# A change to a kernel

A Trainium2 kernel in raw Bass. Each change is traced through the code before it is run; then its result is given, and at the end why.

## The inputs

From the reference program:

~~~python
kernel_name = 'mk_gnn_preln_d4_gnn_r32_9c6296'
~~~

The reference program's inputs, by name, type and shape:

~~~text
x: float32 [3125, 128]
src: int32 [50000]
dst: int32 [50000]
edge_attr_16: float32 [50000, 16]
edge_attr_4: float32 [50000, 4]
edge_attr_8: float32 [50000, 8]
node_type_4: int32 [3125]
L1_gnn_W1: float32 [160, 128]
L1_gnn_b1: float32 [128]
L1_gnn_W2: float32 [128, 128]
L1_gnn_b2: float32 [128]
L2_gnn_W_l: float32 [128, 128]
L2_gnn_b_l: float32 [128]
L2_gnn_W_r: float32 [128, 128]
L2_gnn_b_r: float32 [128]
L2_gnn_att: float32 [4, 32]
L2_gnn_bias: float32 [128]
L3_gnn_W_up_s: float32 [32, 32]
L3_gnn_W_up_v: float32 [32, 32]
L3_gnn_W_r1: float32 [8, 8]
L3_gnn_W_r2: float32 [8, 128]
L3_gnn_W_dn_s: float32 [64, 64]
L3_gnn_W_dn_v: float32 [64, 32]
L3_gnn_W_sk_s: float32 [4, 32, 64]
L3_gnn_W_sk_v: float32 [4, 32, 32]
~~~

## The kernel

This version passes the check below. Parts that the changes do not touch are left out, as marked.

~~~python
from contextlib import ExitStack
import concourse.bass as bass
from concourse import mybir
F32 = mybir.dt.float32
BF16 = mybir.dt.bfloat16
I32 = mybir.dt.int32
F32R = mybir.dt.float32r
ALU = mybir.AluOpType
ACT = mybir.ActivationFunctionType
AX = mybir.AxisListType.X
P = 128
NODES, D = 3125, 128
EDGES = 50000
NBLK = -(-NODES // P)
NPAD = NBLK * P
NT = -(-EDGES // P)
NV = NT + NBLK - 1
VB = 5
NB = NV // VB
DEPTH = 3
SB = 4
NS = -(-NV // SB)
CHUNKS = 5
CB = NBLK // CHUNKS
PEEL = 5
LAST = ((NB - 1) % DEPTH, (NB - 1) // DEPTH)
VG = -(-NV // P)
# ... lines 28 to 33 stand in the diff
ROWS = 18 + 4 + 8
SH, RAD = 18, 22
FULL = 74
FIRST = 5
BIG = 1.0e30
LN_EPS = 1e-5
INV_SQRT3 = 0.5773502691896258
MSG = 256
SUM_SCALE = 16.0 ** -0.5 * 8.0 ** -0.5 * 64.0 ** -0.5 * 32.0 ** 0.5
# ... lines 43 to 48 stand in the diff
SPAN = 32
SLOTS = SUBS + -(-NT // SPAN) - 1
OVER = SLOTS - SUBS
SBLK = -(-SLOTS // PER_BLK)
# ... lines 53 to 57 left out
KEYS = NBLK * SUBW
BANKS = 8
ROOM_BIT = 3 * AV
HOTS = 20
RING = 3
ABLK = NBLK * P
HW = D + 2
SA = 17
GRP = 7
NSRC = 448
# ... lines 68 to 78 left out
def gnn_program(nc, x, edge_ids, last_dst, edge_attrs, species, w1a, w1b, b1, w2, row_params, wlr, wup,
                wr1, wr2, wdn_a, wdn_b, wsk, out):
    ctx = ExitStack()
    with ctx:
# ... lines 83 to 92 left out
        radial_rows = dram("radial_rows", [VG * P, 8 * P])
# ... lines 94 to 96 left out
        X = sb("X", [P, NBLK, D])
# ... lines 98 to 104 left out
        HB = place("HB", [P, NBLK * HW])
        H = HB[:, 0:NBLK * D].rearrange("p (b d) -> p b d", b=NBLK)
        HT_AT = NV * 8 + NPAD + 136
        RX = place("RX", [P, HT_AT + 2 * NV * HEADS + 80])
# ... lines 109 to 111 left out
        SCR = place("SCR", [P, 7688])
        AT = place("AT", [P, ROWS, NV + 1])
        EI = place("EI", [P, 5, VW])
# ... lines 115 to 119 left out
        dst_rows = place("dst_rows", [P, VG, 3, P])
        invalid_neg = place("invalid_neg", [P, VG, P])
        begins = place("begins", [P, 4 * NT + 600])
# ... lines 123 to 126 left out
        src_idx = sb("src_idx", [P, NV + 1], I32)
        block_words = sb("block_words", [1, NB], I32)
# ... lines 129 to 133 left out
        zeros_b = sb("zeros_b", [P, KEYS], BF16)
# ... lines 135 to 137 left out
        small = sb("small", [P, 8, NBLK])
# ... lines 139 to 141 left out
        node_max = sb("node_max", [P, NBLK, HEADS])
# ... lines 143 to 145 left out
        tvi = sb("tvi", [P, VG], I32)
        vrow = sb("vrow", [4, P], I32)
        rowi = begins[0:1, 0:2 * NT + 600].bitcast(I32)
# ... lines 149 to 160 left out
        def view(t, offset, dims, parts=P, dt=None):
            t, at = t if isinstance(t, tuple) else (t, 0)
            width = 1
            for n in t.shape[1:]:
                width *= n
            return bass.AP(t, offset + at, [[width, parts]] + [list(d) for d in dims])
# ... lines 167 to 171 left out
        H0 = view(HB, 0, [[HW, NBLK], [1, HW]])
        HIGH0_AT = 2 * VB * NSRC
# ... lines 174 to 186 left out
        def exact(at, dims, parts=P):
            tensor, offset = at
            name = [n for n, u in (("HB", HB), ("RX", RX), ("SCR", SCR), ("AT", AT), ("EI", EI), ("G", G), ("begins", begins)) if u is tensor][0]
            return bass.AP(ALL_R, SIZES[name][0] + offset, [[ALL_W, parts]] + [list(d) for d in dims])
        def both(p, c, w):
            first, second = (high(p, c), low(p, c)) if p else (low(p, c), high(p, c))
# ... lines 193 to 222 left out
        def banks(pair):
            return view(PS, pair % (BANKS // 2) * 1024, [[512, 2], [1, KEYS]])
        STEPS = []
        holds, used = [None] * RING, [-1] * RING
        for i in range(LAYERS):
            nodes = list(range(NBLK)) if i % 2 else list(range(NBLK - 1, -1, -1))
            for b in list(range(NBLK, SBLK)) + nodes:
                n = len(STEPS)
                fetch, last = 0, -1
# ... lines 232 to 245 left out
        BATCH_OF = [list(range(NB * (n - FIRST) // SPREAD, NB * (n + 1 - FIRST) // SPREAD)) if FIRST <= n < FULL else [] for n in range(N_STEP)]
        assert sum(BATCH_OF, []) == list(range(NB))
        XR = view(RX, 0, [[D, NBLK], [1, D]])
        XL_AT = NV * 8 + 8
        XL = view(RX, XL_AT, [[D, NBLK], [1, D]])
        ACC = view(RX, 0, [[MSG, NBLK], [1, MSG]])
        HTF = view(HT, 0, [[1, NPAD]])
        MS_AT = NV * HEADS
        hid = view(RX, 0, [[1, NPAD]])
        bias2 = rows_s[:, 0:D]
        att = rows_s[:, D:2 * D]
# ... lines 257 to 263 stand in the diff
        FILLS = attr_fills(range(2)) + [(g, j) for g in range(VG) for j in range(2)] + attr_fills(range(2, VG))
        KINDS_AT, KINDS_END, N_FILL = 10, 10 + 2 * VG, 7 * VG
        LAST_ATTRS = N_FILL - 5
        def of_kind(f):
            return KINDS_AT <= f < KINDS_END
        def nth(f):
            return f - KINDS_AT if of_kind(f) else f if f < KINDS_AT else f - 2 * VG
# ... lines 271 to 405 left out
        def s(name):
            if name not in S:
                S[name] = sem(name)
            return S[name]
# ... lines 410 to 431 left out
        def _(sp):
            sp.dma_start(rowi[:, 0:NT], last_dst).then_inc(s("last_loaded"), 16)
            sp.wait_ge(s("constants_made"), 1)
            sp.dma_start(X[:, 0:NBLK - 1, :], x[0:(NBLK - 1) * P, :].rearrange("(b p) d -> p b d", p=P)).then_inc(s("x_loaded"), 16)
            sp.dma_start(X[0:NODES - (NBLK - 1) * P, NBLK - 1, :], x[(NBLK - 1) * P:NODES, :]).then_inc(s("x_loaded"), 16)
            sp.wait_ge(s("blocks_turned"), 1)
# ... lines 438 to 454 stand in the diff
            for b in range(SBLK):
                copied = sp.value_load(store_words[0:1, b:b + 1], min_val=PER_BLK // 2, max_val=SLOTS // 2) if b < NBLK else SLOTS // 2
                sp.wait_ge(s("pair_copied"), copied)
# ... lines 458 to 463 left out
            for n, (i, b, slot, fetch, last) in enumerate(STEPS):
# ... lines 465 to 467 left out
                if fetch:
                    sp.wait_ge(s("block_summed"), last + 1)
                    m = NBLK * ROWS_OF[b]
                    sp.dma_start(exact((RX, slot * ABLK), [[1, m]]).bitcast(F32), adjacency[b][:, 0:m]).then_inc(s(f"block_moved{slot}"), 16)
            SP_HIDDEN = RG // 2 + DEPTH + 2
            sp.wait_ge(s("attrs_summed"), NB)
            sp.dma_start(view(AT, SPECIES_AT + NPAD + SPECIES * OUTW, [[1, VW]], 1).bitcast(I32),
                         block_of_visit.rearrange("g v -> (g v)").rearrange("(o n) -> o n", o=1)).then_inc(s("blocks_in"), 16)
            for i in range(2):
                src = XL
                for c in range(CHUNKS):
                    sp.wait_ge(s("table_ready"), CHUNKS * i + c + 1)
                    sp.dma_start(tables[i][c * CB * P:(c + 1) * CB * P, :].rearrange("(b p) d -> p b d", p=P),
                                 src[:, c * CB:(c + 1) * CB]).then_inc(s("table_written"), 16)
                if i == 0:
                    sp.wait_ge(s("attrs_summed"), NB)
                    sp.dma_start(view(AT, SKIP_AT, [[1, SPECIES * OUTW]]), wsk).then_inc(s("species_loaded"), 16)
                    sp.dma_start(radial, radial_rows.rearrange("v (a e) -> (v a) e", e=P)[0:RG * P, :].rearrange("(g p) e -> p g e", p=P)).then_inc(s("radial_loaded"), 16)
# ... lines 486 to 499 left out
                if i == 1:
                    def load_hidden(k, p, m):
                        if late(k, DEPTH):
                            sp.wait_ge(s("conv_weights_made"), k - DEPTH + 1)
                        sp.dma_start(bc(SCR, CH_AT + p * P, [[1, P]], 8 * VB),
                                     radial_hidden[bass.ds(k * 8 * VB, 8 * VB), :]).then_inc(s(f"hidden_back{p}"), 16)
                    batches(sp, load_hidden)
            for piece_no, (b0, b1) in enumerate(END_PARTS):
                b1 = min(b1, NBLK - 1)
                sp.wait_ge(s("result_ready"), piece_no + 1)
                sp.dma_start(out[b0 * P:b1 * P, :].rearrange("(b p) d -> p b d", p=P), X[:, b0:b1, :]).then_inc(s("out_written"), 16)
            sp.dma_start(out[(NBLK - 1) * P:NODES, :], X[0:NODES - (NBLK - 1) * P, NBLK - 1, :]).then_inc(s("out_written"), 16)
# ... lines 512 to 514 left out
        def _(pool):
            pool.memset(X[:, NBLK - 1, :], 0.0).then_inc(s("constants_made"), 1)
            pool.iota(iota_i[:], pattern=[[1, P]], base=0, channel_multiplier=0).then_inc(s("constants_made"), 1)
            pool.iota(tvi[:], pattern=[[P, VG]], base=0, channel_multiplier=1).then_inc(s("constants_made"), 1)
            pool.iota(stvi[:], pattern=[[P, GA]], base=0, channel_multiplier=1).then_inc(s("constants_made"), 1)
            pool.iota(rowi[:, NT:2 * NT], pattern=[[1, NT]], base=0, channel_multiplier=0).then_inc(s("constants_made"), 1)
            pool.memset(ident[:], 0.0).then_inc(s("constants_made"), 1)
            pool.memset(ones_row[:], 1.0).then_inc(s("constants_made"), 1)
            pool.memset(AT[:, 16:17, :], 1.0).then_inc(s("constants_made"), 1)
            pool.iota(iota_h[:, 0:NSRC], pattern=[[1, NSRC]], base=1, channel_multiplier=0).then_inc(s("constants_made"), 1)
            pool.iota(iota_h[:, NSRC:NSRC + P], pattern=[[1, P]], base=0, channel_multiplier=0).then_inc(s("constants_made"), 1)
            pool.memset(zeros_b[:], 0.0).then_inc(s("constants_made"), 1)
# ... lines 527 to 532 stand in the diff
                pool.indirect_dma_start(built_ids(g), None, edge_ids, at).then_inc(s("built_ids_in"), 16)
            pool.wait_ge(s("tiles_found"), 1)
            for g in range(VG):
                at = bass.IndirectOffsetOnAxis(ap=tvi[:, g:g + 1], axis=0)
# ... lines 537 to 554 stand in the diff
            pool.wait_ge(s("block_summed"), FIRST)
            for k in range(NB):
                if k >= FETCH_RING:
                    pool.wait_ge(s("attrs_summed"), k - FETCH_RING + 1)
                at = view(EI, 2 * VW + VB * k + 3, [[1, 1]]).bitcast(I32)
                pool.indirect_dma_start(hot_fetched(k).bitcast(F32), None, group_table, bass.IndirectOffsetOnAxis(ap=at, axis=0)).then_inc(s(f"rows_gathered{k % FETCH_RING}"), 16)
            pool.wait_ge(s("table_written"), written(1))
            for k in range(NS):
# ... lines 563 to 568 left out
                for q in range(SIZE[k]):
                    v = SB * k + q
                    pool.indirect_dma_start(score_rows(k)[:, q], None, tables[0],
                                            bass.IndirectOffsetOnAxis(ap=src_idx[:, v:v + 1], axis=0)).then_inc(s(gathered(k)), 16)
            pool.wait_ge(s("species_loaded"), 32)
            pool.tensor_copy(view(AT, SPECIES_AT, [[1, NPAD]]), view(AT, SPECIES_AT, [[1, NPAD]]).bitcast(I32)).then_inc(s("species_ready"), 1)
            for i, name in ((1, "conv"),):
                pool.wait_ge(s("table_written"), written(i + 1))
                def gather(k, p, m):
                    if late(k, DEPTH):
                        pool.wait_ge(s("messages_ready"), k - DEPTH + 1)
                    for q in range(VB):
                        pool.indirect_dma_start(G[:, p, q, :], None, tables[i],
                                                bass.IndirectOffsetOnAxis(ap=src_idx[:, VB * k + q:VB * k + q + 1], axis=0)
# ... lines 583 to 585 left out
        def _(act):
            load_all(act)
            def deviation(n):
# ... lines 589 to 600 stand in the diff
                for f in range(first, last):
                    act.wait_ge(s("fill_turned"), f + 1)
                    dst, src = fill_copy(f)
                    act.copy(dst, src).then_inc(s("fill_copied_act"), 1)
            act.wait_ge(s("constants_made"), 11)
            copy_fills(0, KINDS_AT)
            for g in range(GA):
                w = min(P, NVA + 1 - g * P)
# ... lines 609 to 621 stand in the diff
                act.copy(view(SCR, g * 512, [[1, w]], 32), PS[0:32, 4 + g % 2, 0:w]).then_inc(s("mt_ready"), 1)
            def copy_picked(g):
                act.wait_ge(s("mt_ready"), 7 + g)
                act.wait_ge(s("src_means_picked"), g + 2)
                act.copy(view(SCR, g * NSRC, [[1, NSRC]], 16), PS[0:16, 6 + g % 2, 0:NSRC]).then_inc(s("mt_ready"), 1)
            def dst_hot(k):
# ... lines 628 to 630 left out
                act.copy(attr_parts(p)[:, :, 0:16], view(AT, VB * k, [[1, VB], [NV + 1, 16]]))
                for q in range(VB):
                    ins = act.activation(OHD(p)[:, q], iota[:], ACT.Abs, bias=view(EI, 3 * VW + VB * k + q, [[1, 1]]), scale=-1.0)
# ... lines 634 to 637 left out
                act.activation(OHD(p), OHD(p), ACT.Relu, bias=1.0, scale=-1.0).then_inc(s("dst_hot"), 1)
            def copy_low(n):
# ... lines 640 to 644 left out
                act.copy(low_sums[0:ROWS_OF[b], n % 2, 0:w], PS[0:ROWS_OF[b], n % 2, 0:w]).then_inc(s("low_copied"), 1)
            def select_over(n):
# ... lines 647 to 650 left out
                for j in range(OBLK):
                    tile = view(sel_tile(OBLK * u + j), 0, [[1, P]])
                    act.activation(tile, iota[:], ACT.Abs, bias=node_of_row[:, j, b:b + 1], scale=-1.0).then_inc(s("sel_made"), 1)
                    act.wait_ge(s("sel_made"), 2 * (OBLK * u + j) + 1)
                    act.activation(exact(sel_tile(OBLK * u + j), [[1, P]]), tile, ACT.Relu, bias=1.0, scale=-1.0).then_inc(s("sel_made"), 1)
            act.wait_ge(s("near_stored"), 16 * VG)
            for j in range(SLOTS // 2):
                word = act.value_load(pair_words[0:1, j:j + 1], min_val=0, max_val=(RING * PER_BLK + OVER) << 16)
                act.wait_ge(s("visit_built"), (word & 1023) + 1)
# ... lines 660 to 662 left out
                for q in range(2):
                    to = wide(((word >> (10 + 6 * q)) & 63) << 4, SUBW)
                    ins = act.copy(to, view(PS, (2 * j + q) % BANKS * 512, [[SUBW, NBLK], [1, SUBW]]))
                ins.then_inc(s("pair_copied"), 1)
# ... lines 667 to 672 stand in the diff
                    if STEPS[n + 1][1] < NBLK:
                        select_over(n + 1)
                    if n + 1 == FIRST:
# ... lines 676 to 689 left out
            for g in range(7):
                w = min(4, NBLK - 4 * g) * P
                act.wait_ge(s("hidden_made"), g + 1)
                act.activation(hid[:, g * 512:g * 512 + w], PS[:, 2 + g % 5, 0:w], ACT.Identity, bias=b1_s[:, 0:1]).then_inc(s("hidden_biased"), 1)
            norm_part(2)
            def sum_one_hot(j):
# ... lines 696 to 710 left out
                act.activation(hot, hot, ACT.Relu, bias=1.0, scale=-1.0).then_inc(s("sum_hot"), 1)
            act.wait_ge(s("sum_words_made"), 1)
            for k in range(N_STEPS):
                if 1 <= k <= RG // 2:
                    act.wait_ge(s("hidden_pre_made"), k)
                    act.activation(view(SCR, RADIAL_AT + (k - 1) * 256, [[1, 256]]), PS[:, 5, 0:256], ACT.Silu,
                                   scale=8.0 ** -0.5).then_inc(s("radial_hidden_ready"), 1)
# ... lines 718 to 730 left out
            for half, (b0, b1) in enumerate(HALVES):
                act.wait_ge(s("elu_arg"), half + 1)
                act.activation(XR[:, b0:b1, :], H[:, b0:b1, :], ACT.Relu, scale=-1.0).then_inc(s("elu_exp"), 1)
                act.wait_ge(s("elu_exp"), 2 * half + 1)
                act.activation(XR[:, b0:b1, :], XR[:, b0:b1, :], ACT.Exp, scale=-1.0).then_inc(s("elu_exp"), 1)
            norm_part(3)
            for g in range(1, 7, 2):
                act.wait_ge(s("up_made"), g + 1)
                act.activation(view(RX, XL_AT + g * 512, [[1, 4 * P]]), PS[:, g, :], ACT.Copy, scale=32.0 ** -0.5).then_inc(s("up_copied_act"), 1)
# ... lines 740 to 742 left out
            def weights_and_hot(k, p):
                act.wait_ge(s("conv_weights_made"), k + 1)
                act.copy(bc(SCR, W_AT + p * VB * P, [[1, VB * P]]), bc(PS, 5 * 512, [[1, VB * P]])).then_inc(s("conv_weights"), 1)
# ... lines 746 to 751 left out
                if k % SKIP_STEP == 1 and 0 <= b < NBLK:
                    act.wait_ge(s("skip_made"), b + 1)
                    act.activation(skip_sum(b), PS[:, 7, 0:OUTW], ACT.Copy, scale=0.5 * 32.0 ** -0.5).then_inc(s("skip_copied"), 1)
                act.wait_ge(s("conv_distance"), k + 1)
                oh = OH[:, p].rearrange("p a b -> p (a b)")
                act.activation(oh, oh, ACT.Relu, bias=1.0, scale=-1.0).then_inc(s("conv_hot"), 1)
# ... lines 758 to 764 left out
            for b in range(NBLK):
# ... lines 766 to 768 left out
                act.activation(view(SCR, AC_AT + (b % 4) * 256, [[1, 256]]), PS[:, b % 4, 0:256], ACT.Copy, scale=SUM_SCALE).then_inc(s("final_copied"), 1)
# ... lines 770 to 774 left out
        def _(dve):
            steps = [0]
            def done(ins):
                steps[0] += 1
                ins.then_inc(s("dve_step"), 1)
                dve.wait_ge(s("dve_step"), steps[0])
            def mark(ins):
                steps[0] += 1
                ins.then_inc(s("dve_step"), 1)
                return steps[0]
# ... lines 785 to 794 stand in the diff
                    done(ins)
                for b in range(NBLK):
# ... lines 797 to 809 stand in the diff
                    w = min(4, NBLK - 4 * g) * P
                    dve.wait_ge(s("h_turned"), 7 * n + g + 1)
                    dve.tensor_copy(HTF[:, g * 512:g * 512 + w], PS[:, turn_bank(n, g), 0:w]).then_inc(s("ht_ready"), 1)
# ... lines 813 to 816 left out
            dve.tensor_copy(tv[:, 0, :], tvi[:])
            done(dve.tensor_scalar(stv[:, 5, 0:VG].bitcast(I32), tvi[:], 4, None, ALU.arith_shift_right))
            done(dve.tensor_copy(stv[:, 5, 0:VG], stv[:, 5, 0:VG].bitcast(I32)))
            dve.tensor_copy(bv[:], stvi[:])
            done(dve.tensor_copy(rowf[:, NT:2 * NT], rowi[:, NT:2 * NT]))
# ... lines 822 to 866 left out
            dve.tensor_scalar(stv[:, 2, 0:2], stv[:, 2, 0:2], float(NVA), None, ALU.min).then_inc(s("merge_found"), 1)
# ... lines 868 to 872 left out
            dve.tensor_copy(tvi[:], tv[:, 2, :]).then_inc(s("tiles_found"), 1)
            done(dve.tensor_tensor(tv[:, 3, :], tv[:, 0, :], tv[:, 2, :], ALU.subtract))
            done(dve.tensor_scalar(tv[:, 4, :], tv[:, 3, :], float(NBLK - 1), None, ALU.min))
            dve.tensor_scalar(tv[:, 5, :], tv[:, 4, :], -float(P), None, ALU.mult).then_inc(s("blocks_ready"), 1)
# ... lines 877 to 889 left out
            dve.memset(small[:, 7, :], 0.0).then_inc(s("words_made"), 1)
# ... lines 891 to 899 left out
            ids_of = lambda i: view(RX, IDS_AT + i * P, [[3 * P, GA], [1, P]]).bitcast(I32)
# ... lines 901 to 905 left out
            done(dve.tensor_tensor(key_word(0).bitcast(I32), key_word(0).bitcast(I32), key_word(1).bitcast(I32), ALU.bitwise_or))
            dve.tensor_scalar(key_word(1).bitcast(I32), ids_of(0), P - 1, None, ALU.bitwise_and)
            dve.tensor_copy(key_word(2), key_word(2).bitcast(I32))
            done(dve.tensor_scalar(key_word(0), key_word(0).bitcast(I32), 1.0, None, ALU.add))
            dve.tensor_copy(keys_of(1), key_word(1).bitcast(I32))
            for g in range(GA):
# ... lines 912 to 923 stand in the diff
            st = [view(RX, i * P, [[5 * P, VG], [1, P]]) for i in range(5)]
            kind_word = lambda i: view(HB, i * VG * P, [[P, VG], [1, P]])
            sixteenth, group = kind_word(0).bitcast(I32), kind_word(1).bitcast(I32)
            va, vb, vc = kind_word(2), kind_word(3), kind_word(4)
            done(dve.tensor_copy(view(dst_rows, 0, [[1, VG * 3 * P]]), view(HT, 0, [[1, VG * 3 * P]]).bitcast(I32)))
            dve.tensor_copy(st[0], id_part(0))
            dve.tensor_scalar(sixteenth, raw_src, 4, None, ALU.arith_shift_right)
            done(dve.tensor_tensor(st[3], id_part(1), view(tv, 5 * VG, [[1, VG], [0, P]]), ALU.add))
            dve.tensor_copy(view(RX, 20 * P, [[1, VG * P // 2]]).bitcast(mybir.dt.int16).rearrange("p (g v) -> p g v", g=VG), st[3])
# ... lines 933 to 967 stand in the diff
            done(dve.tensor_tensor(over_sub, jumps[:], iota[:, 1:1 + OVER], ALU.subtract))
            done(dve.tensor_scalar(rest, stv[:, 5, 0:1], -float(SUBW), bv[:, 0:1], ALU.mult, ALU.add))
            done(dve.tensor_scalar(sixteenth, iota[:, 0:2], float(PER_BLK), stv[:, 5, 0:1], ALU.mult, ALU.add))
            done(dve.tensor_tensor(in_slot, view(iota, 0, [[0, 2], [1, OVER]]), per_part(7, 2, OVER), ALU.is_equal))
            done(dve.tensor_tensor(in_slot, in_slot, view(SCR, HIGH0_AT, [[0, 2], [1, OVER]]), ALU.mult))
            done(dve.tensor_reduce(over_rows, in_slot, AX, ALU.add))
            done(dve.tensor_scalar(over_rows, over_rows, float(SUBW), rest, ALU.mult, ALU.add))
            for j in range(OBLK):
                done(dve.tensor_scalar(node_of_row[:, j], iota[:, 0:NBLK], -float(P), over_rows[:, j:j + 1], ALU.mult, ALU.add))
            high0, low0 = exact((SCR, HIGH0_AT), [[D, NBLK], [1, D]]), exact((HB, 0), [[HW, NBLK], [1, D]])
            dve.memset(exact((SCR, HIGH0_AT + NBLK * D), [[1, 2]]).bitcast(F32), 0.0)
# ... lines 979 to 984 left out
            dve.memset(small[:, 7, :], 0.0).then_inc(s("sage_ready"), 1)
# ... lines 986 to 989 left out
            def attr_batch(k):
# ... lines 991 to 1007 left out
                dve.wait_ge(s("dve_step"), split)
# ... lines 1009 to 1013 left out
                dve.wait_ge(s("dve_step"), left_made)
                left_made = mark(dve.tensor_copy(part16(1), left))
                dve.tensor_tensor(into(1), member, by_group(LOW_AT), ALU.mult)
                dve.wait_ge(s("dve_step"), left_made)
                left_made = mark(dve.tensor_tensor(left, left, part16(1), ALU.subtract))
                src_hot_of(2)
                dve.wait_ge(s("dve_step"), left_made)
                dve.tensor_copy(part16(2), left).then_inc(s("attrs_hot"), 1)
            def split_sums(n):
# ... lines 1023 to 1033 left out
                dve.tensor_tensor(exact((tensor, at + w), [[1, D]], m), scratch[0:m], exact((tensor, at), [[1, D]], m).bitcast(F32),
                                  ALU.subtract).then_inc(s("over_split"), 1)
                dve.wait_ge(s("over_split"), OBLK * i + b - NBLK + 1)
            def update_node(n):
# ... lines 1038 to 1055 left out
                if i < LAYERS - 1:
                    added = mark(added)
                    dve.wait_ge(s("dve_step"), split)
                    dve.tensor_tensor(exact(low(1 - p, b), [[1, D]]), scratch, part(high(1 - p, b)), ALU.subtract).then_inc(s("block_updated"), 1)
                    dve.wait_ge(s("dve_step"), added)
# ... lines 1061 to 1065 left out
            def attr_means():
                dve.wait_ge(s("attrs_summed"), NB)
# ... lines 1068 to 1071 left out
                dve.tensor_copy(view(SUMS, 2 * NSRC, [[SA, GRP], [1, SA]], LA), view(ident, SA - 1, [[SA, GRP], [0, SA]], LA)).then_inc(s("means_ready"), 1)
# ... lines 1073 to 1078 left out
            for n in range(N_STEP):
# ... lines 1080 to 1092 left out
                if n == FULL + 2:
                    dve.wait_ge(s("src_means_picked"), 1)
                    src_sums = view(SUMS, 0, [[1, NSRC]], LA)
                    dve.tensor_tensor(src_sums, src_sums, PS[0:LA, 2, 0:NSRC], ALU.mult).then_inc(s("means_ready"), 1)
# ... lines 1097 to 1117 left out
            for g in range(7):
# ... lines 1119 to 1122 left out
                if (4 * g + w) // CB > 4 * g // CB:
                    dve.wait_ge(s("xl_copied"), g + 1)
                    dve.memset(small[:, 6, :], 0.0).then_inc(s("table_ready"), 1)
# ... lines 1126 to 1147 left out
            def rate(k):
# ... lines 1149 to 1156 left out
                if 1 <= k <= NS:
                    n1 = SIZE[k - 1]
                    dve.wait_ge(s("dve_step"), leaky[k - 1])
# ... lines 1160 to 1168 left out
                if 1 <= k <= NS:
                    dve.wait_ge(s("dve_step"), weighted)
# ... lines 1171 to 1179 left out
            def join_ends():
                first = lambda at, n: PS[0:4, 0, at:at + n]
                last = lambda at, n: PS[0:4, 1, at:at + n]
# ... lines 1183 to 1200 left out
            def pack_words():
                dve.wait_ge(s("blocks_in"), 32)
                at = SPECIES_AT + NPAD + SPECIES * OUTW
                word = sum_words[0:1, 0:NS]
                shifted = view(AT, at + VW, [[1, NS]], 1).bitcast(I32)
# ... lines 1206 to 1210 left out
                dve.memset(small[:, 6, :], 0.0).then_inc(s("sum_words_made"), 1)
            def scan_visits(i):
# ... lines 1213 to 1217 left out
                dve.tensor_tensor(masked, rows_of(PS, p0, n, Z_PS, [[P, HEADS], [1, P]]),
                                  rows_of(invalid_neg, p0, n, g * P, [[0, HEADS], [1, P]]), ALU.add).then_inc(s("turned_read"), 1)
# ... lines 1220 to 1244 left out
            def take_carries(i):
# ... lines 1246 to 1256 left out
                dve.memset(small[:, 6, :], 0.0).then_inc(s("to_turn"), 1)
# ... lines 1258 to 1267 left out
            def place_maxima(i):
                g, p0, p1 = GROUPS[i]
                n, v0 = p1 - p0, STARTS[i]
                if i:
# ... lines 1272 to 1274 left out
                    dve.tensor_tensor(dif, view(PS, Z_PS + 12, [[1, HEADS]]), dif, ALU.subtract).then_inc(s("turned_read"), 1)
# ... lines 1276 to 1280 left out
                dve.tensor_tensor(m, m, view(EI, 4 * VW + v0, [[1, n], [0, HEADS]]), ALU.mult).then_inc(s("maxima_placed"), 1)
            def rescale(i):
                v = STARTS[i] - 1
                word = dve.value_load(sum_words[0:1, v // SB:v // SB + 1])
# ... lines 1285 to 1293 left out
                dve.tensor_tensor(both[:, HEADS:8], both[:, HEADS:8], view(AT, ARG_AT, [[1, HEADS]]), ALU.subtract).then_inc(s("rescaled"), 1)
# ... lines 1295 to 1327 left out
            dve.tensor_tensor(old, old, node_max[:], ALU.subtract).then_inc(s("self_below_max"), 1)
# ... lines 1329 to 1352 left out
            for g in range(7):
                w = min(4, NBLK - 4 * g) * P
                if g % 2 == 0:
                    dve.wait_ge(s("up_made"), g + 1)
                    dve.tensor_scalar(view(RX, XL_AT + g * 512, [[1, w]]), PS[:, g, 0:w], 32.0 ** -0.5, None, ALU.mult).then_inc(s("up_copied"), 1)
                if (4 * g + w // P) // CB > 4 * g // CB:
                    dve.wait_ge(s("up_copied"), g // 2 + 1)
                    dve.wait_ge(s("up_copied_act"), (g + 1) // 2)
                    dve.memset(small[:, 6, g:g + 1], 0.0).then_inc(s("table_ready"), 1)
# ... lines 1362 to 1373 left out
            def where_to_add(k):
                word = dve.value_load(block_words[0:1, bass.ds(k, 1)])
# ... lines 1376 to 1426 left out
            dve.memset(small[:, 7, :], 0.0).then_inc(s("messages_summed"), 1)
            for b in range(NBLK):
                dve.wait_ge(s("update_made"), b + 1)
                dve.scalar_tensor_tensor(view(SCR, b * OUTW, [[1, OUTW]]), PS[:, 4 + b % 4, 0:OUTW], 0.5 * 32.0 ** -0.5, skip_sum(b), ALU.mult, ALU.add).then_inc(s("update_copied"), 1)
                if b + 1 in [b1 for b0, b1 in END_PARTS]:
                    dve.wait_ge(s("update_copied"), b + 1)
                    dve.memset(small[:, 7, :], 0.0).then_inc(s("update_ready"), 1)
                for piece_no, (b0, b1) in enumerate(END_PARTS):
# ... lines 1435 to 1441 left out
                    dve.tensor_tensor(X[:, b0:b1, 0:32], X[:, b0:b1, 0:32], at(0, [[1, 32]]), ALU.add)
                    xv = view(X, b0 * D + 32, [[D, b1 - b0], [3, 32], [1, 3]])
                    dve.tensor_tensor(xv, xv, at(64, [[1, 32], [32, 3]]), ALU.add).then_inc(s("result_ready"), 1)
        @block.tensor
        def _(pe):
            def turn_h(n):
                for b in range(NBLK):
                    if b % 4 == 0:
# ... lines 1450 to 1458 stand in the diff
            pe.wait_ge(s("constants_made"), 8)
            pe.wait_ge(s("merge_ready"), 1)
            pe.matmul(PS[:, 2, 0:NT], ones_row[:], last_of_tile, start=True, stop=True)
# ... lines 1462 to 1474 left out
            pe.transpose(PS[0:4, 1, 0:P], tv[:, 4, :], ident[:]).then_inc(s("blocks_in_psum"), 1)
            pe.wait_ge(s("blocks_turned"), 1)
            def turn_fills(first, last):
# ... lines 1478 to 1486 stand in the diff
                        pe.wait_ge(s("fill_copied_act"), last + 1)
                    n = 4 if j != 1 else 1
                    for i in range(n):
# ... lines 1490 to 1496 stand in the diff
            pe.wait_ge(s("words_made"), 1)
            for g in range(GA):
                pe.wait_ge(s("keys_ready"), g + 1)
# ... lines 1500 to 1504 left out
            turn_fills(KINDS_AT, N_FILL)
            for k in range(AB):
                _, words = nc.values_load_multi_w_load_instructions(bank_words[0:1, k * BANK_W:(k + 1) * BANK_W], engines=[mybir.EngineType.PE], min_val=0, max_val=(BANKS - 1) * 512,
                                                                    skip_runtime_bounds_check_because="a masked and shifted bank number, or the count of a slot")
                pe.wait_ge(s("banks_zeroed"), words[AV] & 255)
# ... lines 1510 to 1514 left out
            def attr_sums(k):
                p = k % 2
                word = pe.value_load(block_words[0:1, k:k + 1])
# ... lines 1518 to 1621 left out
            def turned(k):
                word = pe.value_load(sum_words[0:1, k:k + 1])
# ... lines 1624 to 1640 left out
            def weighted_sums(j):
# ... lines 1642 to 1644 left out
                word = pe.value_load(sum_words[0:1, j:j + 1])
# ... lines 1646 to 1816 left out
~~~

## The check

Each version is built for the chip and then run in the instruction-level simulator with its race detector on. The run must end, and the outputs must be finite and agree with the reference within bounds. A version can fail by a data race, a semaphore race, a deadlock, NaN or inf, wrong values, a read of memory that it has not written, or a refusal by the build. The simulator fills memory that was never written with NaN and refuses most reads of bytes that still belong to an earlier tile. The race detector takes semaphore waits and drains, with what follows from them, as order. Queue order serves between TensorE's matmuls and transposes, except in the row-tile case below; on another engine it does not order a compute instruction's write after an earlier compute instruction's read, whatever the distance. It also counts as data races, when nothing orders them, two engines on one PSUM bank and 32-partition quadrant, reads included; two matmuls from different row tiles of one tiling mode into one bank and quadrant; and two Pool instructions in which different Q7 cores both read or both write the same 16 partitions, the cores being counted from each operand's start partition. A wait on an engine's compute instruction covers its earlier compute instructions. Most reads of SBUF or PSUM bytes last written under another tensor's name are refused, padding included.

## Change 1, to the kernel above

~~~diff
--- before.py
+++ after.py
@@ -28,6 +28,8 @@
 VW = VG * P
 HEADS, C = 4, 32
 N_ATTR = 16 + 4 + 8
+TURNED = 20
+ATTR_RING = 3
 LAYERS = 3
 SPECIES = 4
 CH = 6
@@ -43,6 +45,8 @@
 OUTW = 160
 SEL_RING = 4
 ACT_GROUPS = 3
+NORM_FROM = 8
+SCALED_AT = 12
 SUBW = 16
 SUBS = NPAD // SUBW
 PER_BLK = P // SUBW
@@ -257,7 +261,11 @@
         gat_bias = rows_s[:, 2 * D:3 * D]
         SUMS = (SCR, NPAD)
         assert 2 * NSRC + LA <= 1280
-        attr_rows = view(SCR, 0, [[N_ATTR * P, 2], [1, N_ATTR * P]])
+        def attr_rows(g):
+            return view(SCR, g % ATTR_RING * TURNED * P, [[1, TURNED * P]])
+        last_blocks = view(HB, 5 * VG * P, [[1, NB]], 1).bitcast(I32)
+        RADIAL_IN_AT = HIGH0_AT + 4 * NSRC
+        assert ATTR_RING * TURNED * P <= 7688 and RADIAL_IN_AT + 8 * P <= 7688
         def id_rows(g):
             return view(HT, g * 3 * P, [[1, 3 * P]]).bitcast(I32)
         attr_fills = lambda groups: [(g, j) for g in groups for j in range(2, 7)]
@@ -438,17 +446,10 @@
             sp.dma_start(block_of_visit, vrow[:, 0:P]).then_inc(s("blocks_out"), 16)
             sp.wait_ge(s("blocks_out"), 16)
             sp.dma_start(rowi[:, 2 * NT:2 * NT + VW], block_of_visit.rearrange("g v -> (g v)").rearrange("(o n) -> o n", o=1)).then_inc(s("blocks_in"), 16)
-            def store_radial_rows(g):
-                sp.wait_ge(s(f"attrs_in{g % 2}"), 16 * (g // 2 + 1))
-                sp.dma_start(radial_rows[g * P:(g + 1) * P, :], view(SCR, (g % 2) * N_ATTR * P + 20 * P, [[1, 8 * P]])).then_inc(s(f"radial_rows_stored{g % 2}"), 16)
-            for g in range(2):
-                store_radial_rows(g)
             sp.wait_ge(s("kinds_ready"), 1)
             for g in range(VG):
                 sp.dma_start(dst_in_block[g * P * P:(g + 1) * P * P].rearrange("(p n) -> p n", p=P),
                              view(RX, 20 * P + g * P // 2, [[1, P // 2]]).bitcast(mybir.dt.int16)).then_inc(s("near_stored"), 16)
-            for g in range(2, VG):
-                store_radial_rows(g)
             sp.wait_ge(s("fill_copied_act"), N_FILL)
             sp.dma_start(vector_rows, view(AT, (SH + 1) * (NV + 1), [[1, 3 * (NV + 1)]])).then_inc(s("vectors_moved"), 16)
             sp.wait_ge(s("stores_planned"), 1)
@@ -527,6 +528,17 @@
             pool.wait_ge(s("constants_made"), 6)
             pool.affine_select(out=ident[:], in_=ident[:], compare_op=ALU.not_equal, fill=1.0, base=0,
                                pattern=[[-1, P]], channel_multiplier=1).then_inc(s("constants_made"), 1)
+            def pack_block_words():
+                B0 = 2 * NT
+                word, shifted = block_words[:], last_blocks
+                pool.wait_ge(s("blocks_in"), 16)
+                pool.tensor_copy(word, view(begins, B0, [[VB, NB]], 1).bitcast(I32)).then_inc(s("words_packed"), 1)
+                for q in range(1, VB):
+                    pool.tensor_scalar(shifted, view(begins, B0 + q, [[VB, NB]], 1).bitcast(I32), float(32 ** q), None, ALU.mult).then_inc(s("words_packed"), 1)
+                    pool.wait_ge(s("words_packed"), 2 * q)
+                    if q < VB - 1:
+                        pool.tensor_tensor(word, word, shifted, ALU.add).then_inc(s("words_packed"), 1)
+                        pool.wait_ge(s("words_packed"), 2 * q + 1)
             pool.wait_ge(s("pairs_found"), 1)
             for g in range(GA):
                 at = bass.IndirectOffsetOnAxis(ap=stvi[:, g:g + 1], axis=0)
@@ -537,18 +549,31 @@
                 pool.indirect_dma_start(id_rows(g), None, edge_ids, at).then_inc(s("ids_in"), 16)
             for g in range(VG):
                 at = bass.IndirectOffsetOnAxis(ap=tvi[:, g:g + 1], axis=0)
-                if g >= 2:
-                    pool.wait_ge(s("fill_turned"), 5 * (g - 1))
-                    pool.wait_ge(s(f"radial_rows_stored{g % 2}"), 16 * (g // 2))
-                pool.indirect_dma_start(view(SCR, (g % 2) * N_ATTR * P, [[1, N_ATTR * P]]), None, edge_attrs, at).then_inc(s(f"attrs_in{g % 2}"), 16)
+                if g == ATTR_RING:
+                    pack_block_words()
+                    pool.wait_ge(s("fill_turned"), 5)
+                pool.indirect_dma_start(attr_rows(g), None, edge_attrs, at).then_inc(s(f"attrs_in{g % ATTR_RING}"), 16)
+            pool.wait_ge(s("valid_made"), 1)
+            starts, valid = (view(HB, i * VG * P, [[P, VG], [1, P]]) for i in (2, 3))
+            pool.tensor_tensor(starts, dst_rows[:, :, 1], dst_rows[:, :, 2], ALU.not_equal).then_inc(s("marks_made"), 1)
+            pool.wait_ge(s("marks_made"), 1)
+            pool.tensor_tensor(view(RX, 4 * P, [[5 * P, VG], [1, P]]), starts, valid, ALU.mult).then_inc(s("marks_made"), 1)
+            pool.tensor_scalar(invalid_neg[:], valid, 1.0, BIG, ALU.subtract, ALU.mult).then_inc(s("marks_made"), 1)
             pool.memset(wr1_s[:], 0.0).then_inc(s("radial_zeroed"), 1)
-            pool.wait_ge(s("idx_made"), 1)
-            for i in range(2):
-                pool.wait_ge(s(f"radial_rows_stored{i}"), 32)
+            pool.wait_ge(s("fill_copied_act"), N_FILL)
+            pool.tensor_copy(view(EI, 2 * VW + 3, [[VB, NB]]).bitcast(I32), view(EI, 2 * VW + 3, [[VB, NB]])).then_inc(s("idx_made"), 1)
+            pool.tensor_copy(src_idx[:], EI[:, 0, 0:NV + 1]).then_inc(s("idx_made"), 1)
+            pool.wait_ge(s("idx_made"), 2)
             for c in range(4):
                 pool.tensor_scalar(view(SCR, HIGH0_AT + c * NSRC, [[1, NSRC]]), iota_h[:, 0:NSRC], bv[:, c:c + 1], None, ALU.is_equal).then_inc(s("groups_made"), 1)
             pool.wait_ge(s("groups_made"), 4)
             pool.dma_start(group_table.rearrange("(c p) n -> p c n", p=P), view(SCR, HIGH0_AT, [[NSRC, 4], [1, NSRC]])).then_inc(s("groups_stored"), 16)
+            for g in range(VG):
+                at = bass.IndirectOffsetOnAxis(ap=tvi[:, g:g + 1], axis=0)
+                pool.indirect_dma_start(view(SCR, RADIAL_IN_AT, [[1, 8 * P]]), None, edge_attrs, at, element_offset=TURNED * P).then_inc(s("radial_in"), 16)
+                pool.wait_ge(s("radial_in"), 16 * (g + 1))
+                pool.dma_start(radial_rows[g * P:(g + 1) * P, :], view(SCR, RADIAL_IN_AT, [[1, 8 * P]])).then_inc(s("radial_rows_stored"), 16)
+                pool.wait_ge(s("radial_rows_stored"), 16 * (g + 1))
             pool.wait_ge(s("groups_stored"), 16)
             for r in range(RING):
                 pool.wait_ge(s(f"block_moved{r}"), 16 * stored(r))
@@ -589,12 +614,10 @@
                 act.wait_ge(s("var_ready"), n + 1)
                 act.activation(small[:, 4, :], small[:, 3, :], ACT.Sqrt).then_inc(s("std_ready"), 1)
             def norm_part(n):
-                to = H0[:, :, 0:D] if n == 0 else H
-                if n:
-                    deviation(n)
+                deviation(n)
                 act.wait_ge(s("norm_scales"), n + 1)
                 for b in range(4 * ACT_GROUPS):
-                    ins = act.activation(to[:, b, :], X[:, b, :], ACT.Relu, bias=small[:, 2, b:b + 1], scale=small[:, 5, b:b + 1])
+                    ins = act.activation(H[:, b, :], X[:, b, :], ACT.Relu, bias=small[:, 2, b:b + 1], scale=small[:, 5, b:b + 1])
                     if b % 4 == 3:
                         ins.then_inc(s("normed_act"), 1)
             def copy_fills(first, last):
@@ -609,13 +632,22 @@
                 act.wait_ge(s("keys_turned"), g + 1)
                 act.copy(KS[:, :, g * P:g * P + w], PS[:, key_bank(g), 0:2 * P].rearrange("p (j v) -> p j v", j=2)[:, :, 0:w]).then_inc(s("keys_copied"), 1)
             copy_fills(KINDS_AT, LAST_ATTRS)
-            deviation(0)
+            zeros2 = view(zeros_b, 0, [[0, 2], [1, KEYS]])
+            def clear_banks(first, last):
+                for j in range(first, last):
+                    act.copy(banks(j), zeros2).then_inc(s("banks_zeroed"), 2)
+            act.wait_ge(s("fill_copied_act"), KINDS_END)
+            clear_banks(0, 2)
             copy_fills(LAST_ATTRS, N_FILL)
             act.wait_ge(s("fill_copied_act"), N_FILL)
-            zeros2 = view(zeros_b, 0, [[0, 2], [1, KEYS]])
-            for j in range(BANKS // 2):
-                act.copy(banks(j), zeros2).then_inc(s("banks_zeroed"), 2)
-            norm_part(0)
+            clear_banks(2, 4)
+            deviation(0)
+            def norm_block(b):
+                if b == 0:
+                    act.wait_ge(s("norm_scales"), 1)
+                    act.wait_ge(s("marks_made"), 3)
+                    act.wait_ge(s("words_packed"), 2 * VB - 1)
+                act.activation(H0[:, b, 0:D], X[:, b, :], ACT.Relu, bias=small[:, 2, b:b + 1], scale=small[:, 5, b:b + 1]).then_inc(s("normed_act"), 1)
             def copy_means(g):
                 w = min(4, NBLK - 4 * g) * P
                 act.wait_ge(s("means_turned"), g + 1)
@@ -667,6 +699,8 @@
                 if j < (SLOTS - BANKS) // 2:
                     act.wait_ge(s("pair_copied"), j + 1)
                     act.copy(banks(j), zeros2).then_inc(s("banks_zeroed"), 2)
+                if NORM_FROM <= j < NORM_FROM + NBLK:
+                    norm_block(j - NORM_FROM)
             act.wait_ge(s("sage_ready"), 1)
             for n in range(N_STEP):
                 if n + 1 < N_STEP:
@@ -785,10 +819,11 @@
             def node_stats(n, b):
                 if n == 1:
                     return view(self_score, 6 * b, [[1, 6]]) if b < 16 else view(node_max, 6 * (b - 16), [[1, 6]])
-                return view(RX, XL_AT + 6 * b, [[1, 6]])
-            def norm(n):
-                to = H0[:, :, 0:D] if n == 0 else H
-                mean_var = view(RX, XL_AT + 6 * NBLK, [[2, NBLK], [1, 2]])
+                return view(node_max, 6 * b, [[1, 6]]) if n == 0 and b < 16 else view(self_score, 6 * (b - 16), [[1, 6]]) if n == 0 else view(RX, XL_AT + 6 * b, [[1, 6]])
+            def moments_of(n):
+                return view(self_prob, 0, [[2, NBLK], [1, 2]]) if n == 0 else view(RX, XL_AT + 6 * NBLK, [[2, NBLK], [1, 2]])
+            def moments(n):
+                mean_var = moments_of(n)
                 if n != 1:
                     for b in range(NBLK):
                         ins = dve.bn_stats(node_stats(n, b), X[:, b, :])
@@ -797,13 +832,18 @@
                     ins = dve.bn_aggr(mean_var[:, b], node_stats(n, b))
                 done(ins)
                 dve.tensor_scalar(small[:, 3, :], mean_var[:, :, 1], LN_EPS, None, ALU.add).then_inc(s("var_ready"), 1)
+            def scales(n):
                 dve.wait_ge(s("std_ready"), n + 1)
                 done(dve.reciprocal(small[:, 5, :], small[:, 4, :]))
-                dve.scalar_tensor_tensor(small[:, 2, :], mean_var[:, :, 0], -1.0, small[:, 5, :], ALU.mult, ALU.mult).then_inc(s("norm_scales"), 1)
+                dve.scalar_tensor_tensor(small[:, 2, :], moments_of(n)[:, :, 0], -1.0, small[:, 5, :], ALU.mult, ALU.mult).then_inc(s("norm_scales"), 1)
+            def norm(n):
+                moments(n)
+                scales(n)
+                mean_var = moments_of(n)
                 for b in range(4 * ACT_GROUPS, NBLK):
-                    ins = dve.tensor_scalar(to[:, b, :], X[:, b, :], mean_var[:, b, 0:1], small[:, 5, b:b + 1], ALU.subtract, ALU.mult)
+                    ins = dve.tensor_scalar(H[:, b, :], X[:, b, :], mean_var[:, b, 0:1], small[:, 5, b:b + 1], ALU.subtract, ALU.mult)
                 done(ins)
-                rest = to[:, 4 * ACT_GROUPS:NBLK, :]
+                rest = H[:, 4 * ACT_GROUPS:NBLK, :]
                 dve.tensor_scalar(rest, rest, 0.0, None, ALU.max).then_inc(s("normed_dve"), 1)
             def turned_h(n):
                 for g in range(7):
@@ -912,12 +952,6 @@
                 dve.scalar_tensor_tensor(key_rows(g)[:, 0:P], view(HB, (2 * GA + g) * P, [[1, P]]), stv[:, 3, g:g + 1], view(HB, g * P, [[1, P]]),
                                          ALU.is_equal, ALU.mult).then_inc(s("keys_ready"), 1)
             dve.wait_ge(s("keys_ready"), GA)
-            dve.wait_ge(s("blocks_in"), 16)
-            B0 = 2 * NT
-            done(dve.tensor_copy(block_words[:], view(begins, B0, [[VB, NB]], 1).bitcast(I32)))
-            for q in range(1, VB):
-                done(dve.tensor_scalar(rowi[:, 0:NB], view(begins, B0 + q, [[VB, NB]], 1).bitcast(I32), 5 * q, None, ALU.logical_shift_left))
-                done(dve.tensor_tensor(block_words[:], block_words[:], rowi[:, 0:NB], ALU.bitwise_or))
             dve.wait_ge(s("ids_in"), 16 * VG)
             id_part = lambda i: dst_rows[:, :, i]
             raw_src = view(HT, 0, [[3 * P, VG], [1, P]]).bitcast(I32)
@@ -933,35 +967,32 @@
             dve.tensor_scalar(group, sixteenth, 73.0, 36.0, ALU.mult, ALU.add)
             done(dve.tensor_scalar(va, st[3], 0.0, None, ALU.is_ge))
             dve.tensor_scalar(sixteenth, group, 11, None, ALU.arith_shift_right)
-            done(dve.scalar_tensor_tensor(vb, st[3], float(P - 1), va, ALU.is_le, ALU.mult))
+            dve.scalar_tensor_tensor(vb, st[3], float(P - 1), va, ALU.is_le, ALU.mult).then_inc(s("valid_made"), 1)
+            dve.wait_ge(s("valid_made"), 1)
             done(dve.tensor_copy(vc, sixteenth))
             dve.tensor_scalar(st[2], vc, -float(NSRC), 1.0, ALU.mult, ALU.add)
             done(dve.scalar_tensor_tensor(vc, vb, -64.0, vc, ALU.mult, ALU.add))
             dve.tensor_tensor(st[2], st[2], st[0], ALU.add)
-            dve.tensor_scalar(st[1], vc, 64.0, None, ALU.add)
-            dve.tensor_scalar(invalid_neg[:], vb, 1.0, BIG, ALU.subtract, ALU.mult)
-            done(dve.tensor_tensor(va, id_part(1), id_part(2), ALU.not_equal))
-            dve.tensor_tensor(st[4], va, vb, ALU.mult).then_inc(s("kinds_ready"), 1)
-            dve.wait_ge(s("kinds_ready"), 1)
+            dve.tensor_scalar(st[1], vc, 64.0, None, ALU.add).then_inc(s("kinds_ready"), 1)
             dve.wait_ge(s("x_loaded"), 32)
-            norm(0)
-            dve.wait_ge(s("fill_copied_act"), N_FILL)
-            dve.tensor_copy(view(EI, 2 * VW + 3, [[VB, NB]]).bitcast(I32), view(EI, 2 * VW + 3, [[VB, NB]]))
-            dve.tensor_copy(src_idx[:], EI[:, 0, 0:NV + 1]).then_inc(s("idx_made"), 1)
+            moments(0)
             dve.wait_ge(s("constants_made"), 8)
             def one_hot(dst, kind, k):
                 return dve.tensor_tensor(dst, view(iota, 0, [[0, VB], [1, P]]), view(EI, kind * VW + VB * k, [[1, VB], [0, P]]), ALU.is_equal)
             dve.wait_ge(s("constants_made"), 10)
             dve.wait_ge(s("keys_copied"), GA)
-            for i in range(2):
-                dve.wait_ge(s(f"radial_rows_stored{i}"), 32)
             for v in range(NVA):
+                if v == SCALED_AT:
+                    scales(0)
+                    dve.wait_ge(s("words_packed"), 2 * VB - 2)
+                    dve.tensor_tensor(block_words[:], block_words[:], last_blocks, ALU.bitwise_or).then_inc(s("words_packed"), 1)
                 if v >= HOTS:
                     dve.wait_ge(s("visit_built"), v - HOTS + 1)
                 dve.tensor_scalar(src_hot(v), iota_h[:, NSRC:NSRC + P], KS[:, 1, v:v + 1], None, ALU.is_equal)
                 dve.tensor_scalar(key_hot(v), iota_h[:, 0:KEYS], KS[:, 0, v:v + 1], None, ALU.is_equal).then_inc(s("visit_hot"), 1)
-            dve.wait_ge(s("normed_act"), ACT_GROUPS)
+            dve.wait_ge(s("normed_act"), NBLK)
             dve.wait_ge(s("groups_stored"), 16)
+            dve.wait_ge(s("radial_rows_stored"), 16 * VG)
             sixteenth, rest, over_rows = stv[:, 7, 0:2], stv[:, 5, 1:2], stv[:, 6, 0:2]
             over_sub = view(SCR, HIGH0_AT, [[1, OVER]])
             in_slot = view(SCR, HIGH0_AT + 16, [[OVER, 2], [1, OVER]])
@@ -1450,9 +1481,9 @@
                         if n == 0 and b >= 12:
                             pe.wait_ge(s("ht_ready"), b // 4 - 2)
                         if b < 4 * ACT_GROUPS:
-                            pe.wait_ge(s("normed_act"), ACT_GROUPS * (n + 1) + b // 4 + 1)
+                            pe.wait_ge(s("normed_act"), NBLK + ACT_GROUPS * n + b // 4 + 1)
                         elif b == 4 * ACT_GROUPS:
-                            pe.wait_ge(s("normed_dve"), n + 2)
+                            pe.wait_ge(s("normed_dve"), n + 1)
                     ins = pe.transpose(PS[:, turn_bank(n, b // 4), (b % 4) * P:(b % 4 + 1) * P], H[:, b, :], ident[:])
                     if b % 4 == 3 or b == NBLK - 1:
                         ins.then_inc(s("h_turned"), 1)
@@ -1478,9 +1509,10 @@
                 for f in range(first, last):
                     g, j = FILLS[f]
                     if j == 2:
-                        pe.wait_ge(s(f"attrs_in{g % 2}"), 16 * (g // 2 + 1))
+                        pe.wait_ge(s(f"attrs_in{g % ATTR_RING}"), 16 * (g // ATTR_RING + 1))
                     if f == KINDS_AT:
                         pe.wait_ge(s("kinds_ready"), 1)
+                        pe.wait_ge(s("marks_made"), 2)
                         pe.wait_ge(s("keys_copied"), GA)
                     if nth(f) >= 4:
                         last = max(i for i in range(f) if fill_bank(i) == fill_bank(f))
@@ -1490,7 +1522,7 @@
                         if j < 2:
                             src = view(RX, (5 * g + 4 * j + i) * P, [[1, P]])
                         else:
-                            src = view(SCR, (g % 2) * N_ATTR * P + (4 * (j - 2) + i) * P, [[1, P]])
+                            src = attr_rows(g)[:, (4 * (j - 2) + i) * P:(4 * (j - 2) + i + 1) * P]
                         ins = pe.transpose(PS[:, fill_bank(f), i * P:(i + 1) * P], src, ident[:])
                     ins.then_inc(s("fill_turned"), 1)
             turn_fills(0, KINDS_AT)
~~~

### Trace

1. The hunks in order.
- Constants: TURNED=20, ATTR_RING=3, NORM_FROM=8, SCALED_AT=12.
- `attr_rows(g)` becomes a three-slot ring in SCR. `last_blocks` is placed in HB and `RADIAL_IN_AT` in SCR.
- SP loses `store_radial_rows`.
- Pool gains `pack_block_words`, the marks, the index conversions and the radial round trip.
- ScalarE splits the bank clearing and spreads norm 0 over the pair loop.
- VectorE splits `norm` into `moments` and `scales`. It moves its statistics to node_max, self_score and self_prob, and drops the packing, several kind operations and the waits on `fill_copied_act` and `radial_rows_stored{i}`.
- TensorE gets new `normed_act`, `normed_dve`, `attrs_in` and `marks_made` counts.

2. Sizes. NBLK=25, NT=391, NV=415, NB=83, VG=4, VW=512, N_FILL=28, KINDS_AT=10, KINDS_END=18, LAST_ATTRS=23. The ring is 3*2560=7680 words, and SCR has 7688. HIGH0_AT=2*5*448=4480, the group table ends at 6272, and the radial staging is 6272..7296. Both assertions hold.

3. Attribute ring. Groups 0, 1, 2 take slots 0, 1, 2, and group 3 returns to slot 0. Pool waits `fill_turned` 5, and FILLS 0..4 are group 0, so the reads of slot 0 are finished. TensorE waits `attrs_in0` 16 for g=0 and 32 for g=3. The second DMA is issued only after fill 4 is turned, hence after 16 was met, so increments from two DMAs cannot mix. Turned columns reach (4*4+3+1)*128=2560, the whole slot.

4. Can Pool's stop at g=3 deadlock? `pack_block_words` needs `blocks_in` 16, which SP raises after `blocks_turned`. TensorE passes that same point before `turn_fills(0, KINDS_AT)`. Fills 0..9 need only groups 0 and 1 and ScalarE copies, and ScalarE does `copy_fills(0, KINDS_AT)` early. No cycle shows.

5. Word packing. `words_packed` runs: copy 1; q=1 gives 2, then 3; q=2 gives 4, 5; q=3 gives 6, 7; q=4 gives 8 with no add. Each read or overwrite of `shifted` follows a wait on 2q or 2q+1. VectorE waits 8 and makes 9 with the OR; ScalarE waits 9. Is the arithmetic exact? Block 24 times 32^4 is 25165824, above 2^24 but with few significant bits, so fp32 holds it. The Pool adds have two int32 inputs and an int32 output, which the Trainium skill (GPSIMD Engine Reference) calls exact. VectorE's OR is raw-bit.

6. `last_blocks` is HB words 2560..2642. `kind_word(0..4)` covers 0..2559. The printed key words use HB up to 3*GA*P, which is 1920 if GA is 5. No printed writer meets it until `norm_block`, whose first trip waits `words_packed` 9. Other early HB scratch is left out.

7. Marks. VectorE writes `vb` and raises `valid_made`; that instruction is also the last reader of `va`. Pool then overwrites `va` as `starts`, waits 1, and multiplies into RX words (5g+4)*P, which is st[4]; VectorE writes only st[0..3]. `done(tensor_copy(vc, sixteenth))` follows a wait on `valid_made`, which covers the preceding shift. TensorE waits `kinds_ready` 1 and `marks_made` 2 before turning st[4]. ScalarE waits `marks_made` 3 before overwriting `valid` in HB, and `invalid_neg` reaches VectorE through `normed_act`. All operands are SBUF, so Pool may touch them.

8. Bank clearing. `banks(0)` and `banks(1)` are PSUM banks 0..3, cleared while fills 23..27 may still be arriving. Do those fills use banks 0..3? `fill_bank` is left out. The wait on KINDS_END=18 fits kinds in the low banks and attributes in the high ones; it cannot be proved from print. Banks 4..7 are cleared after N_FILL, and `banks_zeroed` still reaches 8 before the pair loop.

9. Norm 0. Statistics take 16*6=96 words in node_max and 9*6=54 in self_score; node_max has 100. Moments take 50 words of self_prob, whose shape is unprinted. VectorE raises `var_ready`, ScalarE answers `std_ready` before the pair loop, and VectorE reads it at v=12. Since 12<HOTS=20, no `visit_built` wait precedes that, so there is no cycle. `norm_block` runs at j=8..32 out of SLOTS//2=106 trips (SLOTS=200+13-1=212), giving 25 increments. VectorE waits 25 before splitting HB. Each write is H0 row b*130, width 128, the old destination.

10. Later counts. `turn_h(0)` belongs to norm 1: the waits are 25+0+1=26 for the first four blocks and 28 for the third group. ScalarE raises 3 per norm after 25, so these match. `normed_dve` now has no increment for norm 0, and n+1 gives 1. These also match.

11. Index conversion. Pool waits `fill_copied_act` 28 and converts EI and src_idx; `idx_made` reaches 2 and is waited. Pool's own gathers follow. `bv` was written before `valid_made`. VectorE's later reads of EI follow `groups_stored`, which Pool issued after the 28 copies.

12. Radial round trip. The gather writes SCR 6272..7295, waits 16(g+1), stores, and waits 16(g+1) again, so both RAW and WAR are closed. The source is columns 2560..3583 of a 3584-wide row, exactly to the end, assuming the index is scaled by the source row. SP reads `radial_rows` after `attrs_summed` NB, which lies behind VectorE's wait on 64. VectorE's HIGH0 writes also follow that wait.

13. Removed waits before the hot loop. VectorE formerly met `fill_copied_act` 28 and both radial stores before `src_hot(0)`. Now only `keys_copied` GA stands there, while TensorE may still read SCR and RX rows. Do `src_hot`/`key_hot` lie in those bytes? Their definitions are left out. At two bytes per element they need 20*(128+400)/2=5280 words, more than the 4480 below the group table, which the passing code wrote concurrently. One contiguous block in SCR below that table is therefore excluded, though a split placement is not. This is the main open risk.

14. Weighing. Every printed handshake closes, and the counts agree at first, middle and last trips. The riskiest new access is the hot-tile write overlapping attribute turning, whose closing line is unprinted. Next is Pool's write of `starts` over `va`, closed by `pool.wait_ge(s("valid_made"), 1)`. A pass is forecast, and a data race is the likeliest alternative.

Verdict before the run: it passes the check (chance of passing: 66 in 100).

### Result

The version was refused by the build.

~~~text
AssertionError: tensor_tensor on nc.gpsimd: not_equal with in0 dt.float32, in1 dt.float32 and out dt.float32 has no Pool-engine datapath: with a floating-point out the Pool engine runs only pow, or add, subtract and mult on floating-point inputs (neuron-cc: NCC_IBIR766 "the Pool engine only supports pow/add/subtract/mult for float TensorTensor", or NCC_IXCG966 / NCC_IXCG083 when in0 is a 32- or 64-bit integer); use nc.vector.tensor_tensor
  line 1846, in kernel: gnn_program(nc, *handles)
  line 515, in gnn_program: @block.gpsimd
  line 558, in _: pool.tensor_tensor(starts, dst_rows[:, :, 1], dst_rows[:, :, 2], ALU.not_equal).then_inc(s("marks_made"), 1)
~~~

## Trying a fix

The build refuses line 558, `pool.tensor_tensor(starts, dst_rows[:, :, 1], dst_rows[:, :, 2], ALU.not_equal)`: with a floating-point output a Pool tensor_tensor runs only pow, add, subtract and mult. Both inputs and the output are float32. The change set this off by moving the comparison from VectorE; step 7 checked only that the operands lie in SBUF. The other new Pool tensor_tensor lines use an int32 add and a float mult, which the message does not bar. The repair needs the comparison on an engine that has it, before Pool multiplies. VectorE can overwrite `va` once its wait on `valid_made` 1 has closed the read by `vb`, then raise `valid_made` to 2. A Pool subtract and a scalar comparison would rest on another operation not shown to be accepted.

~~~diff
--- before.py
+++ after.py
@@ -554,8 +554,6 @@
                     pool.wait_ge(s("fill_turned"), 5)
                 pool.indirect_dma_start(attr_rows(g), None, edge_attrs, at).then_inc(s(f"attrs_in{g % ATTR_RING}"), 16)
-            pool.wait_ge(s("valid_made"), 1)
+            pool.wait_ge(s("valid_made"), 2)
             starts, valid = (view(HB, i * VG * P, [[P, VG], [1, P]]) for i in (2, 3))
-            pool.tensor_tensor(starts, dst_rows[:, :, 1], dst_rows[:, :, 2], ALU.not_equal).then_inc(s("marks_made"), 1)
-            pool.wait_ge(s("marks_made"), 1)
             pool.tensor_tensor(view(RX, 4 * P, [[5 * P, VG], [1, P]]), starts, valid, ALU.mult).then_inc(s("marks_made"), 1)
             pool.tensor_scalar(invalid_neg[:], valid, 1.0, BIG, ALU.subtract, ALU.mult).then_inc(s("marks_made"), 1)
@@ -646,5 +644,5 @@
                 if b == 0:
                     act.wait_ge(s("norm_scales"), 1)
-                    act.wait_ge(s("marks_made"), 3)
+                    act.wait_ge(s("marks_made"), 2)
                     act.wait_ge(s("words_packed"), 2 * VB - 1)
                 act.activation(H0[:, b, 0:D], X[:, b, :], ACT.Relu, bias=small[:, 2, b:b + 1], scale=small[:, 5, b:b + 1]).then_inc(s("normed_act"), 1)
@@ -970,4 +968,5 @@
             dve.scalar_tensor_tensor(vb, st[3], float(P - 1), va, ALU.is_le, ALU.mult).then_inc(s("valid_made"), 1)
             dve.wait_ge(s("valid_made"), 1)
+            dve.tensor_tensor(va, id_part(1), id_part(2), ALU.not_equal).then_inc(s("valid_made"), 1)
             done(dve.tensor_copy(vc, sixteenth))
             dve.tensor_scalar(st[2], vc, -float(NSRC), 1.0, ALU.mult, ALU.add)
~~~

VectorE ran this comparison before the change, so the build should accept it. Pool waits for both `valid` and `starts`; its multiply and `invalid_neg` raise `marks_made` to 2, which TensorE already awaits and ScalarE now awaits too. No storage is added. The refusal may have hidden others, such as Pool's int32 `tensor_scalar` or `element_offset`, and the overlap of hot tiles with attribute turning remains unprinted. A pass is somewhat likelier than not. Chance of passing: 66 in 100.

The patched version failed with a data race.

~~~text
RaceCondition: Single-core race (core 0)
WRITE(HB) without proper synchronization with prior op READ(HB) which is DVE instruction #71, but this WRITE is only synchronized with DVE instructions through #58.
Prior Instruction I-12777 : DVE TensorScalarPtr wait:S[dve_step]>=51 out=[dt.int32@HB_set+2730:[[3250, 1], [1, 25]]] in=[dt.float32@HB_set+2700:[[3250, 1], [1, 25]], 2, dt.float32@HB_set+2640:[[3250, 1], [1, 25]]] op0=AluOpType.add reverse0=False op1=AluOpType.add reverse1=False apply_transpose=False is_tensor_scalar_addr=False is_scalar_tensor_tensor=True is_tensor_tensor_scan=False negate_second_output=False  update:S[dve_step]++1
[cut]
~~~

### A second try, on top of the first

The first fault is gone: the build passes and a race that it hid shows. VectorE instruction #71 reads HB words 2640..2664 of partition 0, and a later HB write is ordered only after VectorE's #58. The writer is cut off; it is likely Pool's `tensor_scalar` into `last_blocks`, words 2560..2642 of partition 0, which shares 2640..2642. The change placed `last_blocks` there, and Pool's first write waits only for `blocks_in` 16. No VectorE line printed between `keys_ready` and the hot loop has #71's 25-element operands, so it likely stands before the key loop. The old packing followed `keys_ready` GA in VectorE's own queue. Pool needs that wait: it covers all earlier VectorE instructions, whereas another address would rest on unprinted scratch.

~~~diff
--- before.py
+++ after.py
@@ -532,4 +532,5 @@
                 B0 = 2 * NT
                 word, shifted = block_words[:], last_blocks
+                pool.wait_ge(s("keys_ready"), GA)
                 pool.wait_ge(s("blocks_in"), 16)
                 pool.tensor_copy(word, view(begins, B0, [[VB, NB]], 1).bitcast(I32)).then_inc(s("words_packed"), 1)
~~~

The wait puts every VectorE scratch read before `keys_ready` GA ahead of the Pool write, and the `kind_word` views that follow end at 2560. GA is the full count, so no increment is left uncounted. Pool issues the key-id gathers before this point, and fills 0..9 need only groups 0 and 1, so no cycle shows. Unprinted hot tiles, staging in SCR and reuse of `begins` may still race. Chance of passing: 66 in 100.

The patched version passed the check.

The pass confirms that the added wait on `keys_ready` closes the reported race; the patched version was not run on a chip. That the writer is `last_blocks` was a guess, since the message is cut, and that #71 precedes the key loop was a guess at left-out lines. The faults are cured. Given up: the comparison on Pool, and packing, with group 3's gather, beside key building; a wait after the `block_words` copy would likely do. Corrections: "checked only": step 7 also ordered accesses. "waits only for": Pool's queue had also waited on `pairs_found` and `tiles_found`. "not shown to be accepted": the message allows a Pool subtract on floats, and the passing kernel has a Pool `tensor_scalar` with `ALU.is_equal`; only a Pool `tensor_scalar` with `not_equal` is not shown.

## Why change 1 failed

The first rule comes from the message: an ALU operation has to exist on the engine for the dtypes given. Before the change the comparison ran on VectorE, which has it.

The second rule is that SBUF scratch moved to another engine or to other bytes has to be ordered, by waits or drains and what follows from them, after the earlier users of those bytes. `blocks_in` answers for the data to be packed, not for every earlier use of `HB`: by the message, the write was ordered after VectorE's instructions only through #58. Before, packing ran on VectorE with `rowi[:, 0:NB]` as scratch.

On a chip. The build refuses this version, so no program exists and nothing reaches a chip.

The trace in hindsight. Step 7 went wrong. It ordered the accesses around `starts` correctly, then closed legality with "All operands are SBUF, so Pool may touch them". That settles which memory Pool can reach, but not whether Pool has `ALU.not_equal` for float operands. The printed code had the clue: the removed line ran the same operation on `dve`. Float inputs were suggested by `done(dve.tensor_copy(view(dst_rows, ...), ... .bitcast(I32)))`, which converts the ids out of int32.

Step 6 came close to the second fault: it compared `last_blocks` with the printed views and noted that other early HB scratch is left out. It did not ask which wait would order Pool's write after such scratch; by the message, the waits before the racing write covered VectorE only through #58.

Step 14 repeated the first slip and dropped the second doubt: it named the write of `starts` as a riskier access and closed it by a wait, which answers only the ordering question. Step 13 ranked the hot tiles against attribute turning as the main open risk. The patched version adds no wait before the hot loop for that turning and passes, so the check found no race there.

To carry over. When a change moves an elementwise instruction from VectorE to Pool, check the ALU operation together with the input and output dtypes against what Pool supports, separately from memory access and semaphore order. On Pool a `tensor_tensor` with a floating-point output is refused for a comparison such as `not_equal`. Where SBUF scratch moves, see that waits or drains, directly or through other waits, order its first write after every earlier user of those bytes.
